# A change to a kernel

A Trainium2 kernel in Tile. Each change is traced through the code before it is run; then its result is given, and at the end why.

## The inputs

From the reference program:

~~~python
kernel_name = 'mk_xattn_seq_d2_seqx_r2_b4c051'
~~~

The reference program's inputs, by name, type and shape:

~~~text
x: float32 [4, 1024, 512]
ctx_1024: float32 [4, 64, 512]
L0_xattn_Wq_s: float32 [16, 512, 32]
L0_xattn_bq_s: float32 [16, 32]
L0_xattn_Wk_s: float32 [16, 512, 32]
L0_xattn_bk_s: float32 [16, 32]
L0_xattn_Wv_s: float32 [16, 512, 32]
L0_xattn_bv_s: float32 [16, 32]
L0_xattn_W1: float32 [512, 512]
L0_xattn_b1: float32 [512]
L0_xattn_g1: float32 [512]
L0_xattn_be1: float32 [512]
L0_xattn_Wq_c: float32 [16, 512, 32]
L0_xattn_bq_c: float32 [16, 32]
L0_xattn_Wk_c: float32 [16, 512, 32]
L0_xattn_bk_c: float32 [16, 32]
L0_xattn_Wv_c: float32 [16, 512, 32]
L0_xattn_bv_c: float32 [16, 32]
L0_xattn_W2: float32 [512, 512]
L0_xattn_b2: float32 [512]
L0_xattn_g2: float32 [512]
L0_xattn_be2: float32 [512]
L0_xattn_g3: float32 [512]
L0_xattn_be3: float32 [512]
L0_xattn_Wf1: float32 [512, 2048]
L0_xattn_bf1: float32 [2048]
L0_xattn_Wf2: float32 [2048, 512]
L0_xattn_bf2: float32 [512]
L1_xattn_Wt: float32 [512, 512]
L1_xattn_bt: float32 [512]
L1_xattn_Wv: float32 [512, 512]
L1_xattn_bv: float32 [512]
L1_xattn_Wg: float32 [512, 1024]
L1_xattn_bg: float32 [512]
L1_xattn_gamma: float32 [512]
L1_xattn_beta: float32 [512]
~~~

## The kernel

This version passes the check below. Parts that the changes do not touch are left out, as marked.

~~~python
import math
from contextlib import ExitStack
import concourse.bass as bass
import concourse.tile as tile
from concourse import mybir
from concourse._compat import with_exitstack
from concourse.masks import make_identity
F32 = mybir.dt.float32
FR = mybir.dt.float32r
AF = mybir.ActivationFunctionType
ALU = mybir.AluOpType
AX = mybir.AxisListType
PSUM = bass.MemoryType.PSUM
DRAM = bass.MemoryType.DRAM
P = 128
B, T, C, H = 4, 1024, 512, 16
DH = C // H
S = 64
FF = 4 * C
NC = C // P
NF = FF // P
TG = 512
NJ = TG // P
NG = T // TG
NT = T // P
HG = P // DH
EPS = 1e-5
QSCALE = math.sqrt(DH)
MASKED = 1e38
FAR = 1e37
TOP = 3e38
COLS = ["bq_s", "bk_s", "bv_s", "g1", "be1", "g2", "be2", "bq_c", "bk_c", "g3", "be3", "bt", "bv1", "bf1"]
COL_AT = {name: NC * i for i, name in enumerate(COLS)}
NCOLS = NC * (len(COLS) - 1) + NF
ROWS = ["b1", "b2", "bv_c", "bf2", "gamma", "beta", "bg", "bv1"]
def raw(ap):
    return ap.bitcast(F32)
@with_exitstack
def decoder_then_fusion(ctx: ExitStack, tc: tile.TileContext, x, ctxT, cols, rows,
# ... lines 40 to 42 left out
    const = ctx.enter_context(tc.tile_pool(name="const", reuse_waits="tile", bufs=1))
    small = ctx.enter_context(tc.tile_pool(name="small", reuse_waits="tile", bufs=8))
    dram = ctx.enter_context(tc.tile_pool(name="dram", bufs=1, space=DRAM))
    def chunks(w):
        return w.rearrange("(c p) n -> p c n", p=P)
    def load_row(pool, name, eng=None):
        i = ROWS.index(name)
        t = pool.tile([P, C], F32, tag=f"row_{name}", name=f"row_{name}")
        (eng or nc.scalar).dma_start(t, rows[i : i + 1, :].to_broadcast([P, C]))
        return t
    def split(hi, lo, src, uid, lo_eng=None):
        nc.scalar.copy(hi, src)
        (lo_eng or nc.vector).tensor_tensor(lo, src, hi, ALU.subtract)
    def split_biased(hi, lo, src, bias):
        nc.scalar.activation(hi, src, AF.Identity, bias=bias)
        nc.vector.scalar_tensor_tensor(lo, src, bias, hi, ALU.add, ALU.subtract)
    def load_split(pool, stage, w, name, sign=1.0, eng=None, tag="stage", width=C):
        k, n = w.shape[0] // P, w.shape[1]
        hi = pool.tile([P, k, n], FR, tag=f"{name}_hi", name=f"{name}_hi")
        lo = pool.tile([P, k, n], FR, tag=f"{name}_lo", name=f"{name}_lo")
        for c in range(k):
            for m in range(0, n, C):
                st = stage.tile([P, width], F32, tag=tag, name=f"st_{name}_{c}_{m}")[:, :C]
# ... lines 66 to 74 left out
    def products(ps, a, b, n_terms, a_at, b_at, extra=None):
        last = n_terms - 1
        for c in range(n_terms):
            for k, (i, j) in enumerate(((0, 0), (0, 1), (1, 0))):
                nc.tensor.matmul(ps, a_at(a[i], c), b_at(b[j], c), start=c == 0 and k == 0,
                                 stop=extra is None and c == last and k == 2)
        if extra is not None:
            nc.tensor.matmul(ps, extra[0], extra[1], start=False, stop=True)
    def product_steps(psum_of, a, b, a_at, b_at, width, end):
        held = {}
        def step(c):
            if c == 0:
                held["ps"] = psum_of()
            for k, (i, j) in enumerate(((0, 0), (0, 1), (1, 0))):
                nc.tensor.matmul(held["ps"], a_at(a()[i], c), b_at(b()[j], c),
                                 start=c == 0 and k == 0, stop=c == NC - 1 and k == 2)
            if c == NC - 1:
                end(held["ps"])
        return [(3 * width, lambda c=c: step(c)) for c in range(NC)]
    def run(*streams, speed=None, sooner=None):
        speed = [v for v, s in zip(speed or [1.0] * len(streams), streams) if s]
        sooner = [v for v, s in zip(sooner or [0] * len(streams), streams) if s]
        streams = [s for s in streams if s]
        left = [sum(t for t, _ in s) or 1 for s in streams]
        total, at = list(left), [0] * len(streams)
        while any(i < len(s) for i, s in zip(at, streams)):
            k = min((k for k in range(len(streams)) if at[k] < len(streams[k])),
                    key=lambda k: (1 - left[k] / total[k]) / speed[k])
            t, f = streams[k][at[k]]
            if sooner[k]:
                with tc.high_priority(offset=sooner[k]):
                    f()
            else:
                f()
            left[k] -= t
            at[k] += 1
    ident = const.tile([P, P], F32, tag="ident", name="ident")
    make_identity(nc, ident)
    ident_r = const.tile([P, P], FR, tag="ident_r", name="ident_r")
    nc.vector.tensor_copy(ident_r, ident)
    colv = const.tile([P, NCOLS], F32, tag="colv", name="colv")
    nc.scalar.dma_start(colv, cols)
    neg_half = const.tile([P, 1], F32, tag="neg_half", name="neg_half")
    nc.gpsimd.memset(neg_half, -0.5)
    nbq = const.tile([P, 2 * NC], F32, tag="nbq", name="nbq")
# ... lines 120 to 122 left out
    def col(name, c):
        at = COL_AT[name] + c
        return colv[:, at : at + 1]
    def moments(src, uid):
        stats = small.tile([P, nc.vector.BN_STATS_DIM], F32, tag="stats", name=f"stats_{uid}")
        nc.vector.bn_stats(stats, src)
        mv = small.tile([P, nc.vector.BN_AGGR_DIM], F32, tag="mv", name=f"mv_{uid}")
        nc.vector.bn_aggr(mv, stats)
        rstd = small.tile([P, 1], F32, tag="rstd", name=f"rstd_{uid}")
        nc.gpsimd.tensor_scalar(rstd, mv[:, 1:2], 1.0, EPS, ALU.mult, ALU.add)
        nc.gpsimd.tensor_tensor(rstd, rstd, neg_half, ALU.pow)
        return mv[:, 0:1], rstd
    def normalise(dst, src, uid):
        mean, rstd = moments(src, uid)
        nc.vector.tensor_scalar(dst, src, mean, rstd, ALU.subtract, ALU.mult)
    def normalised_T(parts, tiles, g, be, uid, new_psum):
        for c in range(NC):
            tp = new_psum(f"tpn_{uid}_{c}")
            for j, t in enumerate(tiles):
                nc.tensor.transpose(tp[:, j * P : (j + 1) * P], t[:, c * P : (c + 1) * P], ident)
            nc.scalar.activation(tp, tp, AF.Identity, bias=col(be, c), scale=col(g, c))
            split(parts[0][:, c, :], parts[1][:, c, :], tp, f"{uid}_{c}")
    groups = [(b, n) for b in range(B) for n in range(NG)]
    def dram_tiles(name, keys, shape):
        return {k: dram.tile(shape, F32, tag=f"{name}_{'_'.join(map(str, k))}",
                             name=f"{name}_{'_'.join(map(str, k))}") for k in keys}
    q_dram, k_dram = (dram_tiles(f"{w}d", [(b, n, g) for b, n in groups for g in range(NC)],
                                 [2 * DH, HG * TG]) for w in "qk")
    v_dram = dram_tiles("vd", [(b,) for b in range(B)], [P, NT, C])
    av_dram = dram_tiles("avd", [(b, n, g) for b, n in groups for g in range(NC)], [P, TG])
# ... lines 153 to 157 left out
    wm_dram = dram.tile([P, 2, NC, C], F32, tag="wm_d", name="wm_d")
    side_dram = dram.tile([3, B, C], F32, tag="side_d", name="side_d")
    gate_bias_dram = dram.tile([1, C], F32, tag="gb_d", name="gb_d")
    agree0_dram = dram.tile([1, B], F32, tag="a0_d", name="a0_d")
    kc_dram = dram.tile([P, NC * B * S], F32, tag="kc_d", name="kc_d")
    vc_dram = dram.tile([B * S, C], F32, tag="vc_d", name="vc_d")
    def setup(psum, rows_pool, stage_pool):
        held = {}
        def row(name):
            held[name] = load_row(rows_pool, name)
        def load(name, w):
            held[name] = stage_pool.tile([P, NC, C], F32, tag="w", name=name, bufs=2)
            nc.scalar.dma_start(held[name], chunks(w))
        def halve(pool, name, tag=None):
            parts = [pool.tile([P, NC, C], FR, tag=f"{tag or name}{k}", name=f"{name}{k}") for k in range(2)]
            for c in range(NC):
                split(parts[0][:, c], parts[1][:, c], held[name][:, c], f"{name}_{c}")
            held[name] = parts
        def halve_small(name, src):
            shape = [P, NC, src.shape[-1]]
            parts = [rows_pool.tile(shape, FR, tag=f"{name}{k}", name=f"{name}{k}") for k in range(2)]
            nc.vector.tensor_copy(parts[0], src)
            nc.vector.tensor_tensor(parts[1], src, parts[0], ALU.subtract)
            held[name] = parts
        def put(ps, m, bias, dst, uid):
            out_row = rows_pool.tile([P, C], F32, tag="side", name=f"side_{uid}", bufs=2)
            if bias is None:
                nc.vector.tensor_copy(out_row[:m], ps[:m])
            else:
                nc.vector.tensor_tensor(out_row[:m], ps[:m], held[bias][:m], ALU.add)
            nc.sync.dma_start(dst, out_row[:m])
        def across(a, m, w, bias, dst, uid):
            return product_steps(lambda: psum(f"psp_{uid}")[:m], lambda: held[a], lambda: held[w],
                                 lambda t, c: t[:, c, :], lambda t, c: t[:, c, :], C,
                                 lambda ps: put(ps, m, bias, dst, uid))
        def across_raw(a, m, w, bias, dst, uid):
            def step(c):
                if c == 0:
                    held["ps"] = psum(f"psp_{uid}")[:m]
                nc.tensor.matmul(held["ps"], held[a][:, c, :], held[w][:, c, :], start=c == 0, stop=c == NC - 1)
                if c == NC - 1:
                    put(held["ps"], m, bias, dst, uid)
            return [(4 * C, lambda c=c: step(c)) for c in range(NC)]
        def matrix(pool):
            def loads():
                load("wt", Wt)
                load("wgt", WgT[:C])
                row("bg")
                row("bv1")
                row("bv_c")
                bt = rows_pool.tile([P, NC, 1], F32, tag="bt", name="bt")
                nc.vector.tensor_copy(bt.rearrange("p c n -> p (c n)"), colv[:, COL_AT["bt"] : COL_AT["bt"] + NC])
                halve_small("bt", bt)
            def split_loads():
                halve(pool, "wt")
                halve(pool, "wgt")
                load("wvT", WvT)
                load("wgv", WgT[C:])
            def merged(ps, o):
                parts = [rows_pool.tile([P, C], FR, tag=f"wm{k}", name=f"wm{k}_{o}") for k in range(2)]
                split(parts[0], parts[1], ps, f"wm_{o}")
                for k in range(2):
                    nc.sync.dma_start(wm_dram[:, k, o], raw(parts[k]))
# ... lines 221 to 226 left out
        def context(pool):
            def load_context():
                held["kcT"] = pool.tile([P, NC, B * S], F32, tag="kcT", name="kcT_a")
                held["ct"] = [pool.tile([P, NC, B * S], FR, tag=f"ct{k}", name=f"ct{k}") for k in range(2)]
                held["pooled"] = rows_pool.tile([P, NC, B], F32, tag="pooled", name="pooled")
                for c in range(NC):
                    st = rows_pool.tile([P, C], F32, tag="side", name=f"st_ct_{c}", bufs=2)[:, : B * S]
                    nc.scalar.dma_start(st, ctxT[c * P : (c + 1) * P, :])
                    split(held["ct"][0][:, c], held["ct"][1][:, c], st, f"ct_{c}")
                    nc.vector.tensor_reduce(held["pooled"][:, c], st.rearrange("p (b s) -> p b s", s=S),
                                            AX.X, ALU.add)
                nc.vector.tensor_scalar(held["pooled"], held["pooled"], 1.0 / S, None, ALU.mult)
            def weight(name, w):
                parts = [pool.tile([P, NC, C], FR, tag=f"w{k}", name=f"{name}{k}") for k in range(2)]
                for c in range(NC):
                    st = rows_pool.tile([P, C], F32, tag="side", name=f"st_{name}_{c}", bufs=2)
                    nc.scalar.dma_start(st, chunks(w)[:, c])
                    split(parts[0][:, c], parts[1][:, c], st, f"{name}_{c}")
                held[name] = parts
            def keys(ps, g):
                nc.vector.tensor_scalar(held["kcT"][:, g], ps, col("bk_c", g), None, ALU.add)
                if g == NC - 1:
                    nc.sync.dma_start(kc_dram, held["kcT"].rearrange("p c t -> p (c t)"))
# ... lines 250 to 262 left out
        def vision():
            def project():
                ps = psum("pvp")
                for o in range(NC):
                    for c in range(NC):
                        nc.tensor.matmul(ps[:, o * B : (o + 1) * B], held["wvT"][:, c, o * P : (o + 1) * P],
                                         held["pooled"][:, c, :], start=c == 0, stop=c == NC - 1)
                vpT = rows_pool.tile([P, NC, B], F32, tag="vpT", name="vpT")
                for o in range(NC):
                    nc.vector.tensor_scalar(vpT[:, o, :], ps[:, o * B : (o + 1) * B], col("bv1", o), None,
                                            ALU.add)
                held["vpT"] = vpT
            def constant():
                ps = psum("pag0")
                for c in range(NC):
                    nc.tensor.matmul(ps[:1, :B], col("bt", c), held["vpT"][:, c, :], start=c == 0,
                                     stop=c == NC - 1)
                agree0 = rows_pool.tile([1, B], F32, tag="agree0", name="agree0")
                nc.vector.tensor_copy(agree0, ps[:1, :B])
                nc.sync.dma_start(agree0_dram, agree0)
# ... lines 283 to 287 left out
    def self_attention(ph):
        QST, KST = 3, 4
        STACK_ORDER = ["qs2", "ks0", "ks1", "qs0", "qs1", "ks2", "ks3"]
        stacks = {}
        for w in STACK_ORDER:
            stk = ph.enter_context(tc.tile_pool(name=f"stk_{w}", reuse_waits="tile", bufs=1))
            stacks[w] = stk.tile([P, HG, TG], FR, tag=w, name=w)
        cst = ph.enter_context(tc.tile_pool(name="cst_a", reuse_waits="tile", bufs=1))
        outp = ph.enter_context(tc.tile_pool(name="out_a", reuse_waits="tile", bufs=2))
        vp = ph.enter_context(tc.tile_pool(name="v_a", reuse_waits="tile", bufs=3))
        ptp = ph.enter_context(tc.tile_pool(name="pt_a", reuse_waits="tile", bufs=4))
        ps_s = ph.enter_context(tc.tile_pool(name="ps_s", reuse_waits="tile", bufs=4, space=PSUM))
        ps_st = ph.enter_context(tc.tile_pool(name="ps_st", reuse_waits="tile", bufs=3, space=PSUM))
        ps_av = ph.enter_context(tc.tile_pool(name="ps_av", reuse_waits="tile", bufs=1, space=PSUM))
        fronts_of = ExitStack()
        ph.push(fronts_of)
        wp = fronts_of.enter_context(tc.tile_pool(name="w_a", reuse_waits="tile", bufs=4))
        xp = fronts_of.enter_context(tc.tile_pool(name="xp_a", reuse_waits="tile", bufs=4))
        xnp = fronts_of.enter_context(tc.tile_pool(name="xn_a", reuse_waits="tile", bufs=1))
        qkp = fronts_of.enter_context(tc.tile_pool(name="qk_a", reuse_waits="tile", bufs=2))
        def psum(name):
            return ps_s.tile([P, TG], F32, tag="s", name=name)
        mask = cst.tile([P, TG], F32, tag="mask", name="mask")
        nc.gpsimd.memset(mask, 0.0)
        nc.gpsimd.affine_select(out=mask[:, TG - P :], in_=mask[:, TG - P :], compare_op=ALU.is_ge,
                                fill=MASKED, base=0, pattern=[[-1, P]], channel_multiplier=1)
        reach = cst.tile([P, P], F32, tag="reach", name="reach")
        nc.gpsimd.memset(reach, -FAR)
        nc.gpsimd.affine_select(out=reach, in_=reach, compare_op=ALU.is_ge, fill=FAR, base=0,
                                pattern=[[1, P]], channel_multiplier=-1)
        ones = cst.tile([P, DH], F32, tag="ones", name="ones")
        nc.gpsimd.memset(ones, 1.0)
        KS, KM = 3 * DH, 3 * DH + 2
        q_stacks = [stacks[f"qs{i}"] for i in range(QST)]
        k_stacks = [stacks[f"ks{i}"] for i in range(KST)]
        def ones_rows():
            for t in k_stacks:
                nc.gpsimd.memset(raw(t[KS:KM]), 1.0)
        AHEAD = 3
        LATENCY = [0.8, 1.2, 0.0]
        xn = {}
        def front(b, n):
            uid = f"s{b}_{n}"
            hs = []
            def load(j):
                i = n * NJ + j
                t = xp.tile([P, C], F32, tag="x", name=f"x_{b}_{i}")
                nc.sync.dma_start(t, x[b, i * P : (i + 1) * P, :])
                normalise(t, t, f"{uid}_{j}")
                hs.append(t)
            def turn():
                parts = [xnp.tile([P, NC, TG], FR, tag=f"xn{n}_{k}", name=f"xn{k}_{uid}") for k in range(2)]
                normalised_T(parts, hs, "g1", "be1", uid, psum)
                xn[b, n] = parts
# ... lines 342 to 344 left out
        def weight_slice(which, i, w):
            t = wp.tile([P, 2, NC, w], FR, tag=f"w{w}", name=f"w{which}_{i}", bufs=None if w == P else 1)
# ... lines 347 to 350 left out
            st = ptp.tile([P, 2, TG], F32, tag="pT", name=f"st_{which}_{i}")
            st = st.rearrange("p a b -> p (a b)")[:, : NC * w].rearrange("p (c n) -> p c n", c=NC)
            nc.sync.dma_start(st, chunks(src)[:, :, i * w : (i + 1) * w])
            nc.scalar.activation(t[:, 0], st, AF.Copy, scale=sign)
            nc.vector.scalar_tensor_tensor(t[:, 1], st, sign, t[:, 0], ALU.mult, ALU.subtract)
            slices[which, i] = dram.tile([P, 2, NC, w], F32, tag=f"w{which}{i}", name=f"w{which}{i}")
            nc.sync.dma_start(slices[which, i], raw(t))
            return t
        ws = {}
        def values(b, n, half):
            def load():
                if n == 0:
                    ws["v"] = weight_slice("v", half, C // 2)
            def end(ps, j):
                v = outp.tile([P, C // 2], F32, tag="vout", name=f"vout_{b}_{n}_{half}_{j}")
                nc.scalar.copy(v, ps)
                nc.sync.dma_start(v_dram[b,][:, n * NJ + j, half * (C // 2) : (half + 1) * (C // 2)], v)
# ... lines 368 to 375 left out
        def project(b, n, g):
            steps = []
            for which, to in (("k", k_dram), ("q", q_dram)):
                def load(which=which):
                    if n == 0:
                        ws[which, g] = weight_slice(which, g, P)
                def end(ps, which=which, to=to):
                    parts = [qkp.tile([P, TG], FR, tag=f"part{k}", name=f"{which}{k}_{b}_{n}_{g}")
                             for k in range(2)]
                    bias = col("bk_s", g) if which == "k" else nbq[:, g : g + 1]
                    split_biased(parts[0], parts[1], ps, bias)
                    for k in range(2):
                        dst = to[b, n, g][k * DH : (k + 1) * DH].rearrange("d (r t) -> r d t", t=TG)
                        nc.sync.dma_start(dst, raw(parts[k]))
# ... lines 390 to 396 left out
        order = list(range(KST))
        k_at, k_held, q_at, v_at = {}, [None] * KST, {}, {}
        def keys_of(u):
            b, g, n = units[u]
            return [(b, g, m) for m in range(n + 1)]
        def load_stacks(u, since):
            b, g, n = units[u]
            used = {k for w in range(since, u + 1) for k in keys_of(w)}
            for m, key in enumerate(keys_of(u)):
                if key in k_held:
                    slot = k_held.index(key)
                else:
                    slot = next(i for i in order if k_held[i] not in used)
                    k_held[slot] = key
# ... lines 411 to 415 left out
                order.append(slot)
                k_at[u, m] = k_stacks[slot]
            v_at[u] = vp.tile([P, NT, P], F32, tag="v", name=f"v_{u}")
            keys = (n + 1) * NJ
            nc.sync.dma_start(v_at[u][:, :keys], v_dram[b,][:, :keys, g * P : (g + 1) * P])
            q_at[u] = q_stacks[u % len(q_stacks)]
            flat = raw(q_at[u]).rearrange("p r t -> p (r t)")
            nc.sync.dma_start(flat[: 2 * DH], q_dram[b, n, g])
            nc.sync.dma_start(flat[2 * DH : 3 * DH], q_dram[b, n, g][:DH])
        def maxima(u):
            b, g, n = units[u]
            held = {}
            def begin():
                held["top"] = small.tile([P, NG, HG * NJ], F32, tag="top", name=f"top_{u}", bufs=2)
            def scores(r, j, m):
                w = (j + 1) * P if m == n else TG
                sc = ps_s.tile([P, TG], F32, tag="s", name=f"s_{u}_{r}_{j}_{m}")
                nc.tensor.matmul(sc[:, :w], q_at[u][:KS, r, j * P : (j + 1) * P],
                                 k_at[u, m][:KS, r, :w], start=True, stop=True)
                at = r * NJ + j
                dst = held["top"][:, m, at : at + 1]
                if m == n:
                    nc.vector.tensor_tensor_reduce(sc[:, :w], sc[:, :w], mask[:, TG - w :],
                                                   1.0, TOP, ALU.add, ALU.min, dst)
                else:
                    nc.vector.tensor_reduce(dst, sc, AX.X, ALU.min)
            steps = [(0, begin)]
            for r in range(HG):
                for j in range(NJ):
                    steps += [((j + 1) * P if m == n else TG, lambda r=r, j=j, m=m: scores(r, j, m))
                              for m in range(n + 1)]
            return steps + [(0, lambda: put_maxima(u, held["top"]))]
        def put_maxima(u, top):
            n, qs = units[u][2], q_at[u]
            least = top[:, 0]
            if n:
                nc.vector.tensor_tensor(least, least, top[:, 1], ALU.min)
            parts = small.tile([P, 2, HG * NJ], FR, tag="mp", name=f"mp_{u}", bufs=2)
            nc.vector.tensor_scalar(parts[:, 0], least, -1.0, None, ALU.mult)
            nc.vector.scalar_tensor_tensor(parts[:, 1], least, -1.0, parts[:, 0], ALU.mult, ALU.subtract)
            tp = ps_s.tile([2 * HG * NJ, P], FR, tag="s", name=f"tpm_{u}")
            nc.tensor.transpose(tp, parts.rearrange("p k m -> p (k m)"), ident_r)
            mT = small.tile([2 * HG * NJ, P], FR, tag="mT", name=f"mT_{u}", bufs=2)
            nc.vector.tensor_copy(mT, tp)
            for k in range(2):
                nc.sync.dma_start(raw(qs[KS + k : KS + k + 1].rearrange("p r (j q) -> p (r j) q", q=P)),
                                  raw(mT[k * HG * NJ : (k + 1) * HG * NJ, :]))
        def attend(u):
            b, g, n = units[u]
            order = [0,7,1,6,2,5,4,3] if n else [0,3,1,2]
            last = order[-1]
            held = {}
            def exps(kb, r):
                c0 = max(0, (kb - n * NJ) * P)
                if r == 0:
                    tag, bufs = ("total", 4) if kb == order[0] else ("pT", None)
                    held[kb] = [ptp.tile([P, 2, TG], F32, tag=tag, name=f"pT_{u}_{kb}_{i}", bufs=bufs)
                                for i in range(2)]
                st = ps_st.tile([P, TG], F32, tag="st", name=f"st_{u}_{kb}_{r}")
                nc.tensor.matmul(st[:, c0:], k_at[u, kb // NJ][:KM, r, (kb % NJ) * P : (kb % NJ + 1) * P],
                                 q_at[u][:KM, r, c0:], start=True, stop=True)
                if kb >= n * NJ:
                    at = slice(c0, c0 + P)
                    nc.vector.tensor_tensor(st[:, at], st[:, at], reach, ALU.max)
                nc.scalar.activation(held[kb][r // 2][:, r % 2, c0:], st[:, c0:], AF.Exp, scale=-QSCALE)
            def weigh(kb):
                c0 = max(0, (kb - n * NJ) * P)
                if kb == order[0]:
                    held["av"] = ps_av.tile([P, TG], F32, tag="av", name=f"av_{u}")
                for r in range(HG):
                    nc.tensor.matmul(held["av"][r * DH : (r + 1) * DH, c0:],
                                     v_at[u][:, kb, r * DH : (r + 1) * DH],
                                     held[kb][r // 2][:, r % 2, c0:], start=kb == order[0], stop=kb == last)
                if kb != order[0]:
                    spare = u + AHEAD - len(units)
                    for i, (t, p) in enumerate(zip(held[0], held[kb])):
                        eng = nc.vector if i and spare >= 0 and (kb % 2 or spare > 1) else nc.gpsimd
                        eng.tensor_tensor(t[:, :, c0:], t[:, :, c0:], p[:, :, c0:], ALU.add)
                if kb == last:
                    avs = outp.tile([P, TG], F32, tag="avs", name=f"avs_{u}", bufs=1)
                    nc.scalar.copy(avs, held["av"])
                    nc.sync.dma_start(av_dram[b, n, g], avs)
            def sums():
                den = ps_st.tile([P, TG], F32, tag="st", name=f"den_{u}")
                for r in range(HG):
                    nc.tensor.matmul(den[r * DH : (r + 1) * DH, :], ones, held[0][r // 2][:, r % 2, :],
                                     start=True, stop=True)
                dens = outp.tile([P, TG], F32, tag="dens", name=f"dens_{u}", bufs=1)
                nc.scalar.copy(dens, den)
                nc.sync.dma_start(den_dram[b, n][g * HG : (g + 1) * HG, :], dens[::DH, :])
            steps = []
            for i, kb in enumerate(order + [None]):
                if kb is not None:
                    w = TG - max(0, (kb - n * NJ) * P)
                    steps += [(w, lambda kb=kb, r=r: exps(kb, r)) for r in range(HG)]
                if i:
                    kb = order[i - 1]
                    w = TG - max(0, (kb - n * NJ) * P)
                    steps.append((4 * w, lambda kb=kb: weigh(kb)))
            return steps, [(5 * TG, sums)]
        pieces = []
        fronts = {at: front(*at) for at in groups}
        for b, g, n in units:
            piece = project(b, n, g)
            if (g, n) == (0, 0) and b == 0:
                piece = fronts[b, 0][0] + [(0, ones_rows)] + fronts[b, 0][1] + fronts[b, 1][0] + piece
            if (g, n) == (0, 0):
                piece = fronts[b, 1][1] + piece if b else piece + fronts[b, 1][1] + values(b, 0, 0)
            if (g, n) == (0, 1):
                piece = piece + values(b, 1, 0)
# ... lines 526 to 535 left out
        def loads(u, since):
            return [(0, lambda: load_stacks(u, since))]
        run(pieces[0])
        load_stacks(0, 0)
        run(maxima(0), pieces[1] + loads(1, 0))
        pieces[AHEAD] = pieces[2] + loads(2, 0) + pieces[AHEAD]
        late = []
        def late_pool(name):
            late.append(tc.tile_pool(name=name, bufs=1, reuse_waits="tile"))
            return late[-1].__enter__()
        def close_late():
            late.pop().__exit__(None, None, None)
        before, first_late = [], len(units) - AHEAD
        for u in range(len(units)):
            if u and u + 2 < len(units):
                load_stacks(u + 2, u)
            main, after = attend(u)
            ahead = maxima(u + 1) if u + 1 < len(units) else []
            if u == first_late:
                fronts_of.close()
                matrix, context, vision = setup(psum, late_pool("rows_a"), late_pool("stage_a"))
                pieces.append(matrix(late_pool("matrix")))
            elif u == first_late + 1:
                close_late()
                pieces.append(context(late_pool("context")))
            elif u == first_late + 2:
                close_late()
                pieces.append(vision())
            fill = pieces[u + AHEAD]
            if u >= first_late:
                lead = next(i for i, (t, _) in enumerate(fill) if t)
                fill.insert(lead, (LATENCY[u - first_late] * sum(t for t, _ in fill), lambda: None))
            run(main[: 3*HG+1] + before + main[3*HG+1 :], ahead, fill, speed=(1.0, 1.2 if u else 2, 1.0), sooner=(20, 20, 0))
            before = after
        run(before)
        while late:
            close_late()
    def cross_attention(ph):
        def pool(name, bufs=1, **kw):
            return ph.enter_context(tc.tile_pool(name=f"{name}_x", bufs=bufs, reuse_waits="tile", **kw))
        w1p, rowp, hp, wqp, xnp, wts = pool("w1"), pool("row"), pool("hp", 4), pool("wq"), pool("xn"), pool("wts")
        sap, avp, xp = pool("sa", side="right"), pool("av", 2, side="right"), pool("xp", 12, side="right")
        ps_mm = ph.enter_context(tc.tile_pool(name="ps_mm_x", reuse_waits="tile", bufs=3, space=PSUM))
        ps_tp = ph.enter_context(tc.tile_pool(name="ps_tp_x", reuse_waits="tile", bufs=1, space=PSUM))
        ps_av = ph.enter_context(tc.tile_pool(name="ps_av_x", reuse_waits="tile", bufs=2, space=PSUM))
        ps_sc = ph.enter_context(tc.tile_pool(name="ps_sc_x", reuse_waits="tile", bufs=2, space=PSUM))
        def psum(name):
            return ps_mm.tile([P, TG], F32, tag="mm", name=name)
        w1 = load_split(w1p, xp, W1, "w1", tag="x")
        b1, b2 = load_row(rowp, "b1"), load_row(wts, "b2")
        big = ph.enter_context(tc.tile_pool(name="big_x", reuse_waits="tile", bufs=1))
        ptp = ph.enter_context(tc.tile_pool(name="pt_x", reuse_waits="tile", bufs=3))
        def parts_of(name, uid, bufs=1):
            pool = {"qT": big, "sa": sap, "xn": xnp}[name]
            return [pool.tile([P, NC, TG], FR, tag=f"{name}{k}", name=f"{name}{k}_{uid}", bufs=bufs)
                    for k in range(2)]
        sas, state = {}, {}
        def self_parts(b, n):
            uid = f"x{b}_{n}"
            flat = "h (a t) -> (h a) t"
            def invert():
                dens = small.tile([P, H * TG // P], F32, tag="dens", name=f"dens_{uid}", bufs=2)
                nc.sync.dma_start(dens, den_dram[b, n].rearrange(flat, t=H * TG // P))
                nc.vector.reciprocal(dens, dens)
                nc.sync.dma_start(inv_dram[b, n].rearrange(flat, t=H * TG // P), dens)
                sas[b, n] = parts_of("sa", uid)
            def divide(g):
                inv = avp.tile([P, TG], F32, tag="inv", name=f"inv_{uid}_{g}")
                src = inv_dram[b, n].rearrange("(g r) t -> g r t", r=HG)
                for r in range(HG):
                    nc.sync.dma_start(inv[r * DH : (r + 1) * DH],
                                      src[g, r : r + 1].to_broadcast([DH, TG]))
                av = avp.tile([P, TG], F32, tag="sav", name=f"sav_{uid}_{g}")
                nc.sync.dma_start(av, av_dram[b, n, g])
                nc.gpsimd.tensor_tensor(av, av, inv, ALU.mult)
                sa = sas[b, n]
                split_biased(sa[0][:, g, :], sa[1][:, g, :], av, col("bv_s", g))
            return [(0, invert)] + [(1, lambda g=g: divide(g)) for g in range(NC)]
        def self_end(b, n):
            uid = f"x{b}_{n}"
            xs, hs, held = [], [], {}
            def load(j):
                i = n * NJ + j
                t = xp.tile([P, C], F32, tag="x", name=f"x_{uid}_{j}")
                nc.sync.dma_start(t, x[b, i * P : (i + 1) * P, :])
                nc.gpsimd.tensor_tensor(t, t, b1, ALU.add)
                xs.append(t)
            def added(ps, j):
                t = xs[j]
                nc.vector.tensor_tensor(t, ps, t, ALU.add)
                h = hp.tile([P, C], F32, tag="xh", name=f"xh_{uid}_{j}")
                normalise(h, t, f"{uid}_{j}")
                nc.gpsimd.tensor_tensor(t, t, b2, ALU.add)
                hs.append(h)
            def turn(c):
                if c == 0:
                    held["xn"], held["q"] = parts_of("xn", uid), parts_of("qT", uid, 2)
                    state[b, n] = xs, held["q"]
                xn = held["xn"]
                tp = psum(f"tpn_{uid}_{c}")
                for j, t in enumerate(hs):
                    nc.tensor.transpose(tp[:, j * P : (j + 1) * P], t[:, c * P : (c + 1) * P], ident)
                nc.scalar.activation(tp, tp, AF.Identity, bias=col("be2", c), scale=col("g2", c))
                split(xn[0][:, c, :], xn[1][:, c, :], tp, f"{uid}_{c}")
            def query(ps, g):
                q = held["q"]
                split_biased(q[0][:, g, :], q[1][:, g, :], ps, nbq[:, NC + g : NC + g + 1])
# ... lines 643 to 657 left out
        def cross(b, n):
            xs, qT = state[b, n]
            keys = kbd[b % 2]
            HH = H // 2
            held = {}
            def spread_keys():
                for r in range(HG):
                    at = slice(r * DH, (r + 1) * DH)
                    block = [t[at, :, r * S : (r + 1) * S] for t in keys]
                    nc.vector.tensor_copy(block[0], kcT[at, :, b, :])
                    nc.vector.tensor_tensor(block[1], kcT[at, :, b, :], block[0], ALU.subtract)
            def scores(j, half):
                uid = f"c{b}_{n * NJ + j}_{half}"
                sc = ps_sc.tile([P, HH, S], F32, tag="sc", name=f"sc_{uid}")
                flat = sc.rearrange("p h s -> p (h s)")
                for k in range(2):
                    g = half * 2 + k
                    products(flat[:, k * HG * S : (k + 1) * HG * S], qT, keys, 1,
                             lambda t, c: t[:, g, j * P : (j + 1) * P], lambda t, c: t[:, g, :])
                top = small.tile([P, HH], F32, tag="topc", name=f"top_{uid}", bufs=2)
                nc.vector.tensor_reduce(top, sc, AX.X, ALU.min)
                pr = ptp.tile([P, HH, S], F32, tag="p", name=f"p_{uid}")
                den = small.tile([P, HH], F32, tag="denc", name=f"den_{uid}", bufs=2)
                if half:
                    nc.vector.tensor_scalar(top, top, QSCALE, None, ALU.mult)
                    for h in range(HH):
                        nc.scalar.activation(pr[:, h], sc[:, h], AF.Exp, scale=-QSCALE,
                                             bias=top[:, h : h + 1], accum_out=den[:, h : h + 1])
                else:
                    nc.vector.tensor_tensor(pr, sc, top.unsqueeze(2).to_broadcast([P, HH, S]), ALU.subtract)
                    nc.scalar.activation(pr, pr, AF.Exp, scale=-QSCALE)
                    nc.vector.tensor_reduce(den, pr, AX.X, ALU.add)
                inv = small.tile([P, HH], F32, tag="invc", name=f"inv_{uid}", bufs=2)
                nc.vector.reciprocal(inv, den)
                nc.gpsimd.tensor_tensor(pr, pr, inv.unsqueeze(2).to_broadcast([P, HH, S]), ALU.mult)
                held[j, half] = pr
            def turn(j, half):
                uid = f"c{b}_{n * NJ + j}_{half}"
                pr = held.pop((j, half)).rearrange("p h s -> p (h s)")
                tp = ps_tp.tile([P, TG], F32, tag="tp", name=f"tpp_{uid}")
                for k in range(4):
                    nc.tensor.transpose(tp[:, k * P : (k + 1) * P], pr[:, k * P : (k + 1) * P], ident)
                pT = ptp.tile([P, 4, P], F32, tag="pT", name=f"pT_{uid}", bufs=2)
                nc.scalar.copy(pT.rearrange("p k q -> p (k q)"), tp)
                held["pT", j, half] = pT
            def weigh(j, half):
                uid = f"c{b}_{n * NJ + j}_{half}"
                if half == 0:
                    held["av", j] = ps_av.tile([P, TG], F32, tag="av", name=f"av_{uid}")
                av, pT = held["av", j], held["pT", j, half]
                for k in range(4):
                    m = half * 4 + k
                    r = (m % 2) * 2 * DH
                    nc.tensor.matmul(av[r : r + 2 * DH, (m // 2) * P : (m // 2 + 1) * P],
                                     vbd[:, b, m, :], pT[:, k, :], start=True, stop=True)
                if half:
                    ca = [ptp.tile([P, NC, P], FR, tag=f"ca{k}", name=f"ca{k}_{uid}", bufs=2)
                          for k in range(2)]
                    flat = [t.rearrange("p c q -> p (c q)") for t in ca]
                    split(flat[0], flat[1], av, uid)
                    held["ca", j] = ca
            def added(ps, j):
                i = n * NJ + j
                nc.vector.tensor_tensor(xs[j], ps, xs[j], ALU.add)
                nc.sync.dma_start(x2_dram[b, i], xs[j])
            def project(j):
                return product_steps(lambda: ps_av.tile([P, C], F32, tag="av", name=f"po_c{b}_{n * NJ + j}"),
                                     lambda: held["ca", j], lambda: w2,
                                     lambda a, c: a[:, c, :], lambda w, c: w[:, c, :], C,
                                     lambda ps: added(ps, j))
            steps = [(0, spread_keys)] if n == 0 else []
            halves = [(j, h) for j in range(NJ) for h in range(2)]
            for k in range(len(halves) + 5):
                if k < len(halves):
                    steps.append((3 * C, lambda at=halves[k]: scores(*at)))
                if 0 <= k - 2 < len(halves):
                    steps.append((2 * C, lambda at=halves[k - 2]: turn(*at)))
                if 0 <= k - 3 < len(halves):
                    steps.append((2 * C, lambda at=halves[k - 3]: weigh(*at)))
                if 0 <= k - 5 and (k - 5) % 2 == 1:
                    steps += project((k - 6) // 2)
            return steps
        ends = [self_end(*at) for at in groups] + [([], [], [], [])] * 3
        run(ends[0][0] + ends[0][1])
        wqc = load_split(wqp, xp, Wq_c, "wqc", sign=-1.0, eng=nc.scalar, tag="x")
        kcT = wts.tile([P, NC, B, S], F32, tag="kcT", name="kcT")
        nc.sync.dma_start(kcT.rearrange("p c b s -> p (c b s)"), kc_dram)
        vbd = wts.tile([P, B, H // 2, 2 * DH], F32, tag="vbd", name="vbd")
# ... lines 746 to 750 left out
        kbd = [[wts.tile([P, NC, HG * S], FR, tag=f"kbd{k}_{i}", name=f"kbd{k}_{i}") for k in range(2)]
               for i in range(2)]
        for pair in kbd:
            for t in pair:
                nc.gpsimd.memset(raw(t), 0.0)
        run(ends[0][2] + ends[1][0])
        run(ends[0][3], ends[1][1])
        w2 = load_split(wts, xp, W2, "w2", eng=nc.scalar, tag="x")
        run(ends[1][2] + ends[2][0])
        for k, at in enumerate(groups):
            later = list(ends[k + 1][3]) + ends[k + 2][2]
            for i, step in enumerate(ends[k + 3][0]):
                later.insert(2 * i, step)
            run(cross(*at), ends[k + 2][1] + later, speed=(1.5,1.0))
    coupling = [const.tile([P, NT], F32, tag=f"coupling_{b}", name=f"coupling_{b}") for b in range(B)]
    gate_dram = dram_tiles("gd", tiles_all, [P, C])
    def feed_forward(ph):
        def pool(name, bufs=1, **kw):
            return ph.enter_context(tc.tile_pool(name=f"{name}_f", bufs=bufs, reuse_waits="tile", **kw))
# ... lines 770 to 774 left out
        def bank(kind, name):
            pools = {"mm": ps_mm, "tp": ps_tp}[kind]
            turn_of[kind] += 1
            return pools[turn_of[kind] % 2].tile([P, TG], F32, tag=kind, name=name)
        def psum_tp(name):
            return bank("tp", name)
        rows_at = {}
        STAY = {1: 12, 2: 8}
# ... lines 783 to 785 left out
        def weight(which, f):
# ... lines 787 to 789 left out
            t = (kept_pools[which, f] if stay else wp).tile([P, 2, C], FR, tag=f"wf{which}", name=f"wf{which}_{f}")
# ... lines 791 to 793 left out
            st = gz.tile([P, C], F32, tag="g", name=f"st_wf{which}_{f}")
            eng = nc.scalar if which == 1 else nc.sync
            if which == 1:
                eng.dma_start(st.rearrange("p (c h) -> p c h", c=NC),
                              chunks(Wf1)[:, :, f * P : (f + 1) * P])
            else:
                eng.dma_start(st, Wf2[f * P : (f + 1) * P, :])
            split(t[:, 0], t[:, 1], st, f"wf{which}_{f}")
            if stay:
                kept[which, f] = t
            else:
                slices[which, f] = dram.tile([P, 2, C], F32, tag=f"wf{which}d{f}", name=f"wf{which}d{f}")
                nc.sync.dma_start(slices[which, f], raw(t))
            return t
        def front(b, n):
            uid = f"f{b}_{n}"
            hs, held = [], {}
            def load(j):
                t = xp.tile([P, C], F32, tag="x", name=f"h_{uid}_{j}")
                nc.sync.dma_start(t, x2_dram[b, n * NJ + j])
                normalise(t, t, f"{uid}_{j}")
                hs.append(t)
            def turn(c):
                if c == 0:
                    held["xn"] = [xnp.tile([P, NC, TG], FR, tag=f"xn{k}", name=f"xn{k}_{uid}")
                                  for k in range(2)]
                xn = held["xn"]
                tp = psum_tp(f"tpn_{uid}_{c}")
                for j, t in enumerate(hs):
                    nc.tensor.transpose(tp[:, j * P : (j + 1) * P], t[:, c * P : (c + 1) * P], ident)
                nc.scalar.activation(tp, tp, AF.Identity, bias=col("be3", c), scale=col("g3", c))
                split(xn[0][:, c, :], xn[1][:, c, :], tp, f"{uid}_{c}")
            return ([(C, lambda j=j: load(j)) for j in range(NJ)],
                    [(TG, lambda c=c: turn(c)) for c in range(NC)], held)
        ys, gps = {}, {}
        def at_end(b):
            return b == B - 1
        def kept_tiles(b):
            return range(NT - NJ, NT) if at_end(b) else ()
        def spare(kept, name):
            if kept:
                return xp.tile([P, C], F32, tag="x", name=name)
            return t2.tile([P, C], F32, tag="gp", name=name)
        def feed(b, n, xn, turns):
            uid = f"f{b}_{n}"
            held, w, acc = {}, {}, []
            def begin():
                if n == 0:
                    rows_at["agree"] = t512.tile([P, C], F32, tag="agree", name=f"agree_{b}", bufs=1)
                    nc.sync.dma_start(rows_at["agree"], side_dram[2, b : b + 1, :].to_broadcast([P, C]))
                for j in range(NJ):
                    y = xp.tile([P, C], F32, tag="y", name=f"y_{uid}_{j}", bufs=5)
                    nc.sync.dma_start(y, x2_dram[b, n * NJ + j])
                    nc.gpsimd.tensor_tensor(y, y, bf2, ALU.add)
                    ys[b, n * NJ + j] = y
            def hidden(ps, f):
                h = t512.tile([P, TG], F32, tag="hT", name=f"hT_{uid}_{f}")
                nc.scalar.activation(h, ps, AF.Relu, bias=col("bf1", f))
                parts = [t512.tile([P, TG], FR, tag=f"hs{i}", name=f"hs{i}_{uid}_{f}") for i in range(2)]
                nc.vector.tensor_copy(parts[0], h)
                nc.vector.tensor_tensor(parts[1], h, parts[0], ALU.subtract)
                held[f] = parts
            def first(f):
                def load():
                    w[1, f] = weight(1, f).rearrange("p k (c h) -> p k c h", c=NC)
                    w[2, f] = weight(2, f)
                return [(0, load)] + product_steps(
                    lambda: bank("mm", f"ph_{uid}_{f}"),
                    lambda: [w[1, f][:, 0], w[1, f][:, 1]], lambda: xn["xn"],
                    lambda w, c: w[:, c, :], lambda t, c: t[:, c, :], TG, lambda ps: hidden(ps, f))
            def second(f):
                def step(j):
                    if f == 0:
                        acc.append(ps_acc.tile([P, C], F32, tag="acc", name=f"acc_{uid}_{j}"))
                    for m, (i0, i1) in enumerate(((0, 0), (0, 1), (1, 0))):
                        nc.tensor.matmul(acc[j], held[f][i0][:, j * P : (j + 1) * P], w[2, f][:, i1],
                                         start=f == 0 and m == 0, stop=f == NF - 1 and m == 2)
                    if f == NF - 1:
                        end(j)
                return [(3 * C, lambda j=j: step(j)) for j in range(NJ)]
            def end(j):
                i = n * NJ + j
                y = ys[b, i]
                nc.vector.tensor_tensor(y, acc[j], y, ALU.add)
                if i not in kept_tiles(b):
                    nc.sync.dma_start(x3_dram[b, i], y)
                junk = t512.tile([P, C], F32, tag="hT", name=f"junk_{uid}_{j}")
                nc.vector.tensor_tensor_reduce(junk, y, rows_at["agree"], 1.0, 0.0, ALU.mult, ALU.add,
                                               coupling[b][:, i : i + 1])
            steps = [(0, begin)]
            for f in range(NF + 1):
                if f < NF:
                    steps += first(f)
                else:
                    steps += turns
                if f:
                    steps += second(f - 1)
            return steps
        def gates(b, n):
            steps = []
            for j in range(NJ):
                i, held = n * NJ + j, {}
                uid = f"o{b}_{i}"
                def turn(i=i, held=held, uid=uid):
                    tp = bank("mm" if i in kept_tiles(b) else "tp", f"tp_{uid}")
                    y = ys[b, i]
                    for c in range(NC):
                        nc.tensor.transpose(tp[:, c * P : (c + 1) * P], y[:, c * P : (c + 1) * P], ident)
                    held["xT"] = [t2.tile([P, NC, P], FR, tag=f"xT{k}", name=f"xT{k}_{uid}", bufs=2)
                                  for k in range(2)]
                    flat = [t.rearrange("p c q -> p (c q)") for t in held["xT"]]
                    split(flat[0], flat[1], tp, uid)
                def end(ps, i=i, uid=uid):
                    gp = spare("gp" if i in kept_tiles(b) else "", f"gp_{uid}")
                    nc.vector.tensor_tensor(gp, ps, rows_at["gb"], ALU.add)
                    if i in kept_tiles(b):
                        gps[i] = gp
                    else:
                        nc.sync.dma_start(gate_dram[b, i], gp)
                steps += [(2 * C, turn)] + product_steps(
# ... lines 914 to 916 left out
        def routing(b):
            cp = coupling[b]
            nc.vector.tensor_scalar(cp, cp, rows_at["a0"][:, b : b + 1], 2.0, ALU.add, ALU.mult)
            top = small.tile([P, 1], F32, tag="topr", name=f"topr_{b}", bufs=2)
            nc.vector.tensor_reduce(top, cp, AX.X, ALU.max)
            ps = psum_tp(f"psr_{b}")
            nc.tensor.transpose(ps[:1, :P], top, ident)
            top1 = small.tile([1, 1], F32, tag="topr1", name=f"topr1_{b}", bufs=2)
            nc.vector.tensor_reduce(top1, ps[:1, :P], AX.X, ALU.max, negate=True)
            ps = psum_tp(f"psb_{b}")
            nc.tensor.matmul(ps[:, :1], rows_at["ones"][:1, :], top1, start=True, stop=True)
            nc.vector.tensor_copy(top, ps[:, :1])
            rw = small.tile([P, NT], F32, tag="rw", name=f"rw_{b}", bufs=2)
            den = small.tile([P, 1], F32, tag="denr", name=f"denr_{b}", bufs=2)
            nc.scalar.activation(rw, cp, AF.Exp, bias=top, accum_out=den)
            ps = psum_tp(f"psd_{b}")
            nc.tensor.matmul(ps[:, :1], rows_at["ones"], den, start=True, stop=True)
            inv = small.tile([P, 1], F32, tag="invr", name=f"invr_{b}", bufs=2)
            nc.vector.reciprocal(inv, ps[:, :1])
            nc.vector.tensor_scalar(rw, rw, inv, None, ALU.mult)
            rows_at["rw"] = rw
            for k, name in enumerate(("vision", "vgate")):
                rows_at[name] = t2.tile([P, C], F32, tag=name, name=f"{name}_{b}")
                nc.sync.dma_start(rows_at[name], side_dram[k, b : b + 1, :].to_broadcast([P, C]))
        def fetch(b, i):
            uid = f"o{b}_{i}"
            if i in kept_tiles(b):
                return gps[i], ys[b, i]
            g, z = [gz.tile([P, C], F32, tag=tag, name=f"{tag}_{uid}") for tag in "gz"]
            nc.sync.dma_start(g, gate_dram[b, i])
            nc.sync.dma_start(z, x3_dram[b, i])
            return g, z
        def fuse(b, i, g, z):
            uid = f"o{b}_{i}"
            rw = rows_at["rw"][:, i : i + 1]
            nc.vector.scalar_tensor_tensor(g, rows_at["vgate"], rw, g, ALU.mult, ALU.add)
            nc.scalar.activation(g, g, AF.Sigmoid)
            nc.vector.scalar_tensor_tensor(g, rows_at["vision"], rw, g, ALU.mult, ALU.mult)
            (nc.vector if at_end(b) and i % 2 else nc.gpsimd).tensor_tensor(g, g, z, ALU.add)
            mean, rstd = moments(g, uid)
            nc.vector.scalar_tensor_tensor(g, g, mean, rows_at["gamma"], ALU.subtract, ALU.mult)
            nc.scalar.activation(g, g, AF.Copy, scale=rstd)
            nc.gpsimd.tensor_tensor(g, g, rows_at["beta"], ALU.add)
            nc.sync.dma_start(out[b, i * P : (i + 1) * P, :], g)
# ... lines 961 to 967 left out
        def constants():
            rows_at["wm"] = [t2.tile([P, NC, C], FR, tag=f"wm{k}", name=f"wm{k}") for k in range(2)]
            for k in range(2):
                nc.sync.dma_start(raw(rows_at["wm"][k]), wm_dram[:, k])
            rows_at["gamma"], rows_at["beta"] = load_row(t2, "gamma"), load_row(t2, "beta")
            rows_at["a0"] = t2.tile([P, B], F32, tag="a0", name="a0")
            nc.sync.dma_start(rows_at["a0"], agree0_dram.to_broadcast([P, B]))
            rows_at["gb"] = t2.tile([P, C], F32, tag="gb", name="gb")
            nc.sync.dma_start(rows_at["gb"], gate_bias_dram.to_broadcast([P, C]))
            rows_at["ones"] = t2.tile([P, P], F32, tag="ones", name="ones_g")
            nc.gpsimd.memset(rows_at["ones"], 1.0)
# ... lines 979 to 1002 left out
_OUT = (B, T, C)
def kernel(**inputs):
# ... lines 1005 to 1010 left out
    def heads(w):
        return w.transpose(1, 0, 2).reshape(C, C)
# ... lines 1013 to 1027 left out
    args = [nc.dram_tensor(k, v.shape, mybir.dt.from_np(v.dtype), kind="ExternalInput").ap()
            for k, v in arrays.items()]
    args.append(nc.dram_tensor("out_0", _OUT, F32, kind="ExternalOutput").ap())
# ... lines 1031 to 1035 left out
~~~

## The check

Each version is built for the chip and then run in the instruction-level simulator with its race detector on. The run must end, and the outputs must be finite and agree with the reference within bounds. A version can fail by a data race, a semaphore race, a deadlock, NaN or inf, wrong values, a read of memory that it has not written, or a refusal by the build. The simulator fills memory that was never written with NaN and refuses most reads of bytes that still belong to an earlier tile. Tile gives a tile its slot at its first write; tiles of one tag take their slots in the order in which the code first writes them, while other ready work may be reordered; a deadlock over slots is found when the kernel is built.

## Change 1, to the kernel above

~~~diff
--- before.py
+++ after.py
@@ -465,19 +465,25 @@
             order = [0,7,1,6,2,5,4,3] if n else [0,3,1,2]
             last = order[-1]
             held = {}
-            def exps(kb, r):
+            def exps(kb, r, m):
                 c0 = max(0, (kb - n * NJ) * P)
+                w = TG - c0
                 if r == 0:
                     tag, bufs = ("total", 4) if kb == order[0] else ("pT", None)
                     held[kb] = [ptp.tile([P, 2, TG], F32, tag=tag, name=f"pT_{u}_{kb}_{i}", bufs=bufs)
                                 for i in range(2)]
-                st = ps_st.tile([P, TG], F32, tag="st", name=f"st_{u}_{kb}_{r}")
-                nc.tensor.matmul(st[:, c0:], k_at[u, kb // NJ][:KM, r, (kb % NJ) * P : (kb % NJ + 1) * P],
-                                 q_at[u][:KM, r, c0:], start=True, stop=True)
+                st = ps_st.tile([P, m, w], F32, tag="st", name=f"st_{u}_{kb}_{r}")
+                for i in range(m):
+                    nc.tensor.matmul(st[:, i], k_at[u, kb // NJ][:KM, r + i, (kb % NJ) * P : (kb % NJ + 1) * P],
+                                     q_at[u][:KM, r + i, c0:], start=True, stop=True)
                 if kb >= n * NJ:
-                    at = slice(c0, c0 + P)
-                    nc.vector.tensor_tensor(st[:, at], st[:, at], reach, ALU.max)
-                nc.scalar.activation(held[kb][r // 2][:, r % 2, c0:], st[:, c0:], AF.Exp, scale=-QSCALE)
+                    nc.vector.tensor_tensor(st[:, :, :P], st[:, :, :P],
+                                            reach.unsqueeze(1).to_broadcast([P, m, P]), ALU.max)
+                for i in range(0, m, 2):
+                    k = min(m, 2)
+                    at = (r + i) % 2
+                    nc.scalar.activation(held[kb][(r + i) // 2][:, at : at + k, c0:], st[:, i : i + k], AF.Exp,
+                                         scale=-QSCALE)
             def weigh(kb):
                 c0 = max(0, (kb - n * NJ) * P)
                 if kb == order[0]:
@@ -507,7 +513,8 @@
             for i, kb in enumerate(order + [None]):
                 if kb is not None:
                     w = TG - max(0, (kb - n * NJ) * P)
-                    steps += [(w, lambda kb=kb, r=r: exps(kb, r)) for r in range(HG)]
+                    m = TG // w if w <= TG // 2 else 1
+                    steps += [(m * w, lambda kb=kb, r=r, m=m: exps(kb, r, m)) for r in range(0, HG, m)]
                 if i:
                     kb = order[i - 1]
                     w = TG - max(0, (kb - n * NJ) * P)
@@ -565,7 +572,8 @@
             if u >= first_late:
                 lead = next(i for i, (t, _) in enumerate(fill) if t)
                 fill.insert(lead, (LATENCY[u - first_late] * sum(t for t, _ in fill), lambda: None))
-            run(main[: 3*HG+1] + before + main[3*HG+1 :], ahead, fill, speed=(1.0, 1.2 if u else 2, 1.0), sooner=(20, 20, 0))
+            with tc.manual_schedule(engines={mybir.EngineType.PE,mybir.EngineType.Activation,mybir.EngineType.DVE,mybir.EngineType.Pool,mybir.EngineType.SP}):
+                run(main[: 3 * HG + 2] + before + main[3 * HG + 2 :], ahead, fill, speed=(1.0, 1.2 if u else 2, 1.0), sooner=(20, 20, 0))
             before = after
         run(before)
         while late:
~~~

### Trace

1. The diff, in order.
 - `exps(kb, r, m)`: handles `m` heads of one key block in one PSUM tile. `st` (pool `ps_st`, tag `st`, 3 banks) changes shape from `[P, TG]` to `[P, m, w]`. There are `m` matmuls, one `max` with a broadcast `reach`, and one Exp per pair of heads into `held[kb]` (pool `ptp`, tags `total` and `pT`).
 - The step list: `m = TG // w if w <= TG // 2 else 1`, `range(0, HG, m)`, step cost `m * w`.
 - The `run` call: the cut for `before` moves from `3*HG+1` = 13 to 14. The whole call is put in `tc.manual_schedule(...)` naming PE, Activation, DVE, Pool and SP.

2. Shapes of `st`. For n=0, `order = [0,3,1,2]` gives w = 512, 128, 384, 256 and m = 1, 4, 1, 2. For n=1, blocks 0 to 4 have w=512 and m=1; block 5 has 384 and m=1; block 6 has 256 and m=2; block 7 has 128 and m=4. The product `m*w` is 512 or 384 fp32, so at most 2048 bytes: one bank. `den` keeps `[P, TG]` under the same tag. Space does not grow.

3. Do several `start=True` matmuls in one bank harm each other? For kb=7, i=0..3 write columns 0–127, 128–255, 256–383 and 384–511. The Trainium skill's PSUM page says that `first_mm` clears written-bits over the whole bank but leaves data alone. Each of these groups is a single matmul with `stop=True`, so nothing accumulates later onto a cleared bit. Columns are disjoint and all `m*w` are written before the Exp reads them. Closed.

4. Is the diagonal still where `reach` applies? Formerly `at = slice(c0, c0+P)` of a 512-column tile; now column 0 of each head row is query column c0, because the moving operand is `q_at[u][:KM, r + i, c0:]`. So `st[:, :, :P]` is the same block, per head. `reach.unsqueeze(1).to_broadcast([P, m, P])` has shape [P, m, 128], the same as `st[:, :, :P]`. One input is in PSUM and one in SBUF, and the fp32 output is in PSUM, which VectorE may write.

5. Destination of Exp. With m=1, `at = r % 2` and k=1: `[P, 1, w]` on both sides. With m=2, r=0 and 2: `at = 0`, k=2, tile index 0 then 1. With m=4, r=0: i=0 writes tile 0 and i=2 writes tile 1, each two heads from `st[:, i : i + 2]`. All four heads are written on `c0:`, exactly what `weigh` reads through `held[kb][r // 2][:, r % 2, c0:]`. Every range begins with r=0, so `held[kb]` always exists. Values agree with the earlier form.

6. Position of `before`. New n=1 list: kb0 4 steps, kb7 1, weigh0 1, kb1 4, weigh7 1, kb6 2, weigh1 1, which is 14. Then `sums` of the previous unit. For n=0: 4, 1, 1, 4, 1, 2, 1 is also 14, with weigh(2) left as the 15th. Tag `total` has four slots, two per unit; unit u+1 takes the slots of u-1, whose `sums` is emitted during run u. Closed: the reader precedes the reuse in code order.

7. Now the scheduling wrapper. Before the change other ready work could overtake a waiting instruction, with `sooner=(20, 20, 0)` putting main and ahead first. `manual_schedule(engines=...)`, by its name and arguments, holds the five named engines to the order of the code. Its body is not printed. The question then becomes: does code order itself ever wait on a slot that a later instruction on the same engine must free?

8. Tag `pT` has 4 slots. Each block except `order[0]` takes two from exps(kb) until weigh(kb). Inside attend alone this is fine: after weigh(7), exps(6) takes the slots of 7.

9. A second user of that tag: `st = ptp.tile([P, 2, TG], F32, tag="pT", name=f"st_{which}_{i}")` in `weight_slice`, reached from `project` when n == 0. The next lines load it by SP, copy it with ACT and DVE, and the projection matmuls on PE use the result. Its early-return lines are left out; for the first batch no slice is stored yet, since `slices[which, i]` is written here. So g=1 (run u=0), g=2 and g=3 can meet it.

10. Run u=0, with main total 10240 and `before` empty. Load of k1 costs 0 and is emitted after the first main step, with `pT` empty. The fill there contains `pieces[2]`, `loads(2, 0)` and `pieces[3]`; two projections are 24576, so q1 comes near progress 0.25 or earlier. Two slots (block 3) are held then, and a third is free. No trouble.

11. Run u=1 (n=1). Main total is 26624 plus 2560 for `sums`, 29184. Taking `units` in b, g, n order (its line is left out) and the fill as `project(0, 2, 0)`, the fill costs 2 × 4 × 1536 = 12288, with the second load at progress 0.5, the two projections in sequence. Main cumulative: kb0 2048, kb7 2560, weigh0 4608, kb1 6656, weigh7 7168, kb6 8192, weigh1 10240, sums 12800, then kb2 to 14848 (0.509), then weigh6.

12. The merge picks the least progress. The last exps of kb2 is emitted at 14336/29184 = 0.491, raising main to 0.509. The fill at 0.5 is then below main, so the q load and its first projection step come out before weigh(6). At that point blocks 6 and 2 hold all four `pT` slots.

13. Follow that in code order. The q stage needs the slot of block 6. That slot is freed after the matmuls of weigh(6) and the add that follows. On PE, weigh(6) stands behind the projection matmul, which waits on the q weights, which wait on the stage. This is a cycle: slot, weight, PE order, slot.

14. If the left-out lines add `values` work (12288) to this piece after the projection, the q load comes at 0.25. Main has then emitted the first exps of kb6 at 7168/29184 = 0.246, while weigh(1) waits until 0.281. Block 1 holds two slots and block 6, whose second tile is not yet written, holds one, so the q load finds a free slot and the same cycle does not form there. Other piece contents could miss the windows.

15. Other tags under code order: `s` tiles of maxima are consumed within a step, and the fill holds one across four steps, with four slots. `v` has three slots and load of u+2 follows the end of u-1. `mp`, `mT` and `top` have two each. None closes a cycle.

16. Weighing. The arithmetic rewrite of exps is sound. The wrapper fixes an order in which a `weight_slice` stage takes a `pT` slot that a later PE instruction must free. That depends on strict ordering by `manual_schedule` and on the piece contents, partly left out, but the plausible content of step 11 hits it. The forecast is a slot deadlock found at build; if the ordering is looser, a pass.

Verdict before the run: it deadlocks (chance of passing: 36 in 100).

### Result

The version deadlocked.

~~~text
DeadlockException: Deadlock detected!
Tile v_4_1473 (needed by I-1474, InstDMACopy from kernel.py::420) is waiting for a slot of tag 'v' of pool 'v_a' (bufs=3); all of that tag's slots are held by v_1_815, v_2_975, v_3_1182.
Tile st_q_2_1338 (needed by I-1339, InstDMACopy from kernel.py::353) is waiting for a slot of tag 'pT' of pool 'pt_a' (bufs=4); all of that tag's slots are held by pT_1_2_0_1320, pT_1_2_1_1321, pT_1_6_0_1270, pT_1_6_1_1271.
If the tiles on a line above must be live at the same time, raise bufs= for their tag or give some of them another tag.
  line 1039, in kernel: with tile.TileContext(nc, schedule_with_timeline_sim=True) as tc:
~~~

## Trying a fix

Step 12 found it: `st_q_2` waits for a `pT` slot while `pT_1_6_*` and `pT_1_2_*` hold all four. The `v_4` wait follows from the stalled unit 1. The stage must leave that tag; the low half of `t` can hold it without new space.

~~~diff
--- before.py
+++ after.py
@@ -349,6 +349,5 @@
                 return t
             src, sign = sources[which]
-            st = ptp.tile([P, 2, TG], F32, tag="pT", name=f"st_{which}_{i}")
-            st = st.rearrange("p a b -> p (a b)")[:, : NC * w].rearrange("p (c n) -> p c n", c=NC)
+            st = raw(t[:, 1])
             nc.sync.dma_start(st, chunks(src)[:, :, i * w : (i + 1) * w])
             nc.scalar.activation(t[:, 0], st, AF.Copy, scale=sign)
~~~

The weight load no longer asks for a `pT` slot, so the projection matmul no longer depends on the later `weigh(6)`. The DMA fills `t[:, 1]`, ACT reads it, then DVE overwrites it element by element through the same view, with the same values and no added space. Remaining risks are the aliased fp32 and float32r views, and another order cycle or race that this deadlock hid. Earlier projections free the weight slots, so a pass is likely. Chance of passing: 77 in 100.

The patched version was refused by the build.

~~~text
DOES NOT COMPILE: [INTERNAL_ERROR] [NCC_INLA001] Unhandled exception with message: === BIR verification failed ===
Reason: Instruction output is consumed by FP32r matmult I-497 but is not rounded to FP32r
Instruction: I-491
Opcode: DMACopy
Instruction Source: (DMACopy: I-491)Source Kernel "kernel:"File "kernel.py",line 352
Output index: 0
Argument AP:
Access Pattern: [[1024,128],[128,4],[1,128]]
Offset: 512
Memory Location: {wk_0_490}@SB<0,132576>(128x4096)#Internal DebugInfo: <wk_0_490||[128, 2, 4, 128]>
[cut]
~~~

### A second try, on top of the first

The first cause is not disproved, but its patch fell short: the build refused it. I-491, the DMA into `wk_0_490`, has offset 512 and pattern [[1024,128],[128,4],[1,128]]. That is `t[:, 1]`. It puts unrounded fp32 into a tile that float32r matmul I-497 reads. The later DVE overwrite does not excuse that write, so the stage needs an F32 tile of its own, outside `pT`. Tag `part0` of `qkp` serves without added space: its users are in the same fill stream, and `end` sends each part out before the next load in that stream. Its slots hold TG fp32 columns, so the stage must be cut into pieces of TG // w blocks: one piece for w=128, two for w=256. The printed text is cut at its end.

~~~diff
--- before.py
+++ after.py
@@ -349,8 +349,11 @@
                 return t
             src, sign = sources[which]
-            st = raw(t[:, 1])
-            nc.sync.dma_start(st, chunks(src)[:, :, i * w : (i + 1) * w])
-            nc.scalar.activation(t[:, 0], st, AF.Copy, scale=sign)
-            nc.vector.scalar_tensor_tensor(t[:, 1], st, sign, t[:, 0], ALU.mult, ALU.subtract)
+            for c in range(0, NC, TG // w):
+                cs = slice(c, c + TG // w)
+                st = qkp.tile([P, TG], F32, tag="part0", name=f"st_{which}_{i}_{c}")
+                st = st.rearrange("p (c n) -> p c n", n=w)
+                nc.sync.dma_start(st, chunks(src)[:, cs, i * w : (i + 1) * w])
+                nc.scalar.activation(t[:, 0, cs], st, AF.Copy, scale=sign)
+                nc.vector.scalar_tensor_tensor(t[:, 1, cs], st, sign, t[:, 0, cs], ALU.mult, ALU.subtract)
             slices[which, i] = dram.tile([P, 2, NC, w], F32, tag=f"w{which}{i}", name=f"w{which}{i}")
             nc.sync.dma_start(slices[which, i], raw(t))
~~~

Only ACT and DVE now write the float32r weight tile on its first load, as in the passing kernel, and the stage is a separate F32 tile. A `part0` slot is freed by the stage's own readers or by earlier part DMAs, never by a later `weigh`, so the cycle of step 13 cannot form. No space is added. The risk left is a second order cycle or race under the strict schedule. Chance of passing: 80 in 100.

The patched version passed the check.

The run confirms that moving the stage out of `pT` removes the deadlock; it was not run on a chip. The patch cures the fault and keeps the strict order. Stages and projection parts now share the two `part0` slots, and 256-column slices load in two pieces. "Only ACT and DVE now write" the weight tile rests on left-out lines 347 to 350. A separate F32 tag in `wp` is another place, space permitting.

## Why change 1 failed

A slot must not wait on work ordered behind its waiter: the rule comes from the message and the code. In the passing kernel the same shared tag was protected by reordering, since a ready `weigh(6)` could overtake the projection.

The first patch brought a second rule, stated by the build: an fp32 DMA from a kernel input into a tile that a float32r matmul reads counts as not rounded to float32r, even if DVE overwrites it later.

On a chip. The build stops while the instructions are being ordered, so no program exists and nothing reaches a chip.

The trace in hindsight. The forecast was right. Steps 11 to 13 decided it. Step 11 has a slip: it writes the piece as `project(0, 2, 0)`, in the order of `units`; the signature is `project(b, n, g)`, so the call is `project(0, 0, 2)`, with n == 0, which is why it loads a slice. The numbers do not depend on it. Step 8 also fits the second block of a unit: the block before it is `order[0]`, whose tiles have tag `total`, so only two `pT` slots are held there, as step 10 counts.

Step 7 guessed the meaning of `manual_schedule`, whose body is not printed; the result supports strict order. Step 11 assumed the order of `units` and the content of the piece from left-out lines; the message's stage tile confirms group 2 and q. The alternative content in step 14 did not occur.

Step 15 cleared `v`. The message lists a `v` tile as waiting too, but the patched version passed with that tag unchanged and the strict order kept, so that wait was a consequence. The trace named no second fault, and the passing run shows none behind the deadlock.

To carry over. When engines are pinned to code order over interleaved streams, take each pool tag, first those that two streams share, and replay the merge: check that no stream asks for a slot whose release stands later on an engine behind work that needs that slot.
